# A change to a kernel

A Trainium2 kernel in raw Bass. Each change is traced through the code before it is run; then its result is given, and at the end why.

## The inputs

From the reference program:

~~~python
kernel_name = 'mk_adaln_attn_ffn_d1_seqx_r8_84e520'
~~~

The reference program's inputs, by name, type and shape:

~~~text
x: float32 [32, 32, 512]
itok_B_78_3631: int32 [32]
itok_Bx16_0_63: int32 [32, 16]
itok_B_207_1644: int32 [32]
L0_cond_log_dt: float32 [32]
L0_cond_C: float32 [32, 64, 2]
L0_cond_log_A_real: float32 [32, 64]
L0_cond_A_imag: float32 [32, 64]
L0_cond_D: float32 [32]
L0_attn_w_qkv: float32 [6144, 512]
L0_attn_w_dense: float32 [512, 4096]
L0_cond2_Wq: float32 [4096, 512]
L0_cond2_Wk: float32 [1024, 512]
L0_cond2_Wv: float32 [1024, 512]
L0_cond2_Wo: float32 [512, 4096]
L0_cond2_q_norm_w: float32 [128]
L0_cond2_k_norm_w: float32 [128]
L0_cond2_k_cache: float32 [64, 32, 8, 128]
L0_cond2_v_cache: float32 [64, 32, 8, 128]
L0_ffn_lora_A: float32 [8, 16, 512]
L0_ffn_lora_B: float32 [8, 512, 16]
L0_ffn_W: float32 [512, 512]
L0_ffn_bias: float32 [512]
L0_ffn_lora_weights: float32 [8]
~~~

## The kernel

This version passes the check below. Parts that the changes do not touch are left out, as marked.

~~~python
from contextlib import ExitStack
import numpy as np
import concourse.bass as bass
from concourse import mybir
F32 = mybir.dt.float32
F32R = mybir.dt.float32r
I32 = mybir.dt.int32
ALU = mybir.AluOpType
ACT = mybir.ActivationFunctionType
X = mybir.AxisListType.X
P = 128
B, S, E = 32, 32, 512
TOK = B * S
EC = E // P
TT = TOK // P
HALF = TOK // 2
HQ, HK, D = 32, 8, 128
G = HQ // HK
# ... lines 19 to 31 left out
    for _ in range(n - 1):
# ... lines 33 to 42 left out
ANG = 2 * I_STEPS + J_STEPS + 2
# ... lines 44 to 54 left out
C_COLS = C_PART + 1
# ... lines 56 to 74 left out
class Chain:
    def __init__(self, eng, sem):
        self.eng, self.sem, self.n = eng, sem, 0
# ... lines 78 to 83 left out
def reduce_angle(step, v, ang, k, turns, row_shift):
# ... lines 85 to 92 left out
    step(v.tensor_scalar(ang, ang, float(np.float32(3.1415925)), float(np.float32(-3.1415925)), ALU.min, ALU.max))
def accurate_exp(step, v, x, r, k, ki):
    step(v.tensor_scalar(x, x, -87.0, 88.0, ALU.max, ALU.min))
    step(v.tensor_scalar(k, x, 1.0 / float(np.log(2.0)), ROUND, ALU.mult, ALU.add))
    step(v.tensor_scalar(k, k, ROUND, None, ALU.subtract))
    step(v.scalar_tensor_tensor(out=r, in0=k, scalar=-LN2[0], in1=x, op0=ALU.mult, op1=ALU.add))
    step(v.scalar_tensor_tensor(out=r, in0=k, scalar=-LN2[1], in1=r, op0=ALU.mult, op1=ALU.add))
    step(v.tensor_scalar(x, r, EXP_TERMS[0], None, ALU.mult))
    for term in EXP_TERMS[1:]:
        step(v.scalar_tensor_tensor(out=x, in0=x, scalar=term, in1=r, op0=ALU.add, op1=ALU.mult))
# ... lines 103 to 109 stand in the diff
        sem = lambda name: ctx.enter_context(nc.semaphore(name))
        modes = sb("modes", [P, 5, B])
# ... lines 112 to 114 left out
        ang = sb("ang", [P, B, ANG])
# ... lines 116 to 141 left out
        toep_in = [sem(f"toep_in{i}") for i in range(4)]
        conv_done = sem("conv_done")
# ... lines 144 to 149 stand in the diff
        block = ctx.enter_context(nc.Block())
        @block.sync
        def _(sp):
            for i, name in enumerate(("log_dt_b", "log_A_real_t", "A_imag_t", "C_re_t", "C_im_t")):
                src = io[name]
                if i == 0:
                    sp.dma_start(modes[:, 0, :], src.partition_broadcast(P)).then_inc(par_in, 16)
                else:
                    for half in range(2):
                        sp.dma_start(modes[64 * half:64 * half + 64, i, :], src).then_inc(par_in, 16)
            sp.dma_start(skip_row[:, :], io["D"].rearrange("(o h) -> o h", o=1)).then_inc(par_in, 16)
            sp.dma_start(len_i[:, :], io["length"].partition_broadcast(P)).then_inc(par_in, 16)
            sp.dma_start(cst[:, :], io["cst"]).then_inc(cst_in, 16)
# ... lines 163 to 168 stand in the diff
            sp.wait_ge(kern_out, 32)
            def load(s_at, slot):
                win = kpad[bass.ds(s_at * (P + E) + 1, P + E - 1)]
                win = bass.AP(tensor=win.tensor, offset=win.offset, ap=[[1, P], [1, E]])
                sp.dma_start(toep[:, slot, :], win).then_inc(toep_in[slot], 16)
            for s in range(S):
                if s >= 4:
# ... lines 176 to 183 stand in the diff
            for c in range(EC):
                act.wait_ge(y_ready, S // 4)
                nc.scalar.activation(y_hi[:, c, :], y[:, c, :, :].rearrange("p b s -> p (b s)"), ACT.Copy).then_inc(hi_ready, 1)
        @block.vector
        def _(v):
# ... lines 189 to 260 left out
            for c in range(EC):
                v.wait_ge(y_ready, S // 4)
                v.wait_ge(hi_ready, c + 1)
                v.tensor_tensor(y_lo[:, c, :], y[:, c, :, :].rearrange("p b s -> p (b s)"),
                                y_hi[:, c, :].bitcast(F32), ALU.subtract).then_inc(split_done, 1)
        @block.tensor
        def _(pe):
            pe.wait_ge(coef_ready, 1)
            for h in range(S):
                last = pe.matmul(p_kern[:, h * J_STEPS:(h + 1) * J_STEPS], coef[:, h, :],
                                 ang[:, h, 2 * I_STEPS:2 * I_STEPS + J_STEPS], start=True, stop=True)
            last.then_inc(kern_done, 1)
            pe.wait_ge(u_in, 32)
            for s in range(S):
                if s % 4 == 0 and s >= 8:
                    pe.wait_ge(y_ready, s // 4 - 1)
                pe.wait_ge(toep_in[s % 4], 16 * (s // 4 + 1))
                for d in range(EC):
                    last = pe.matmul(p_conv[:, s // 4 % 2, s % 4, d:EC, :], toep[:, s % 4, d * P:(d + 1) * P],
                                     u_rev[:, 0:EC - d, s, :], start=(d == 0 and s % 4 == 0), stop=(d == EC - 1),
                                     skip_group_check=True)
                last.then_inc(conv_done, 1)
def three_pass(pe, out, a_hi, a_lo, b_hi, b_lo, start, stop):
# ... lines 284 to 299 stand in the diff
        o_lo = sb("o_lo", [P, G, TOK], F32R)
        v_nat = sb("v_nat", [P, TT, D])
# ... lines 302 to 306 left out
        p_proj = ctx.enter_context(nc.psum_tensor("p_proj", [P, 2, E], F32))
        p_score = ctx.enter_context(nc.psum_tensor("p_score", [P, 2, 4, P], F32))
        p_val = ctx.enter_context(nc.psum_tensor("p_val", [P, 4, 4, P], F32))
        ident = cst[:, C_ID:C_ID + P]
        causal = cst[:, C_CAUSAL:C_CAUSAL + S]
        w_in = sem("w_in")
        w_hi_ready = sem("w_hi_ready")
        w_lo_ready = sem("w_lo_ready")
        wd_in = sem("wd_in")
        wd_hi_ready = sem("wd_hi_ready")
        wd_lo_ready = sem("wd_lo_ready")
        proj_done = sem("proj_done")
# ... lines 319 to 324 stand in the diff
        centred = sem("centred")
        exp_done = sem("exp_done")
# ... lines 327 to 335 left out
        out_added = sem("out_added")
        NV = 2
        VT = NV * TT
        QT = 2 * (G + 1)
# ... lines 340 to 345 stand in the diff
        pick = lambda o, hf, j: o[:, :, :].rearrange("p g (hf bg j s) -> p hf j bg g s", hf=2, j=4, s=S)[:, hf, j]
# ... lines 347 to 363 stand in the diff
                sp.wait_ge(v_stored[i], 16 * VT // 2)
            def body(k, first, last):
                q_col, k_col, v_col = sp.snap(k * (G * D) + G * D), sp.snap(k * D + (HQ + 1) * D), sp.snap(k * D)
                d_row = sp.snap(k * G + G)
                if not first:
# ... lines 369 to 397 stand in the diff
            def exponentials(k, hf):
                act.wait_ge(centred, 2 * k + hf + 1)
                nc.scalar.activation(probs[:, hf, :, :], probs[:, hf, :, :], ACT.Exp).then_inc(exp_done, 1)
            def split_values(k, hf):
                act.wait_ge(val_done, 2 * k + hf + 1)
                for j in range(4):
                    nc.scalar.activation(pick(o_hi, hf, j), p_val[:, j, :, :].rearrange("p bg (g s) -> p bg g s", s=S),
                                         ACT.Copy).then_inc(o_hi_ready, 1)
            def body(k, first, last):
                for i in range(QT):
                    act.wait_ge(proj_done, k * QT + VT + i + 1)
                    hf, head = i // (G + 1), i % (G + 1)
                    if head < G:
                        to = q_t[:, hf * B // 2:(hf + 1) * B // 2, head, :]
                    else:
                        to = k_t[:, hf * HALF:(hf + 1) * HALF].rearrange("p (b s) -> p b s", s=S)
# ... lines 414 to 420 stand in the diff
                copy_turned(k, 1)
# ... lines 422 to 445 stand in the diff
                n = 2 * k + hf + 1
                v.wait_ge(scores_done, n)
# ... lines 448 to 452 left out
                v.tensor_tensor(probs[:, hf, :, :], probs[:, hf, :, :], bc(top[:, hf, :], 2, [P, B // 2, S]),
                                ALU.subtract).then_inc(centred, 1)
# ... lines 455 to 463 left out
            def add_out(k, i):
                v.wait_ge(out_done, k * OT + i + 1)
                at = x_res[:, i % EC, i // EC * HALF:(i // EC + 1) * HALF]
                v.tensor_tensor(at, at, p_proj[:, i % 2, :], ALU.add).then_inc(out_added, 1)
            def split_values(k, hf):
                for j in range(4):
                    v.wait_ge(o_hi_ready, 8 * k + 4 * hf + j + 1)
                    v.tensor_tensor(pick(o_lo, hf, j), p_val[:, j, :, :].rearrange("p bg (g s) -> p bg g s", s=S),
                                    pick(o_hi, hf, j).bitcast(F32), ALU.subtract).then_inc(o_lo_ready, 1)
            def body(k, first, last):
# ... lines 474 to 483 left out
                for i in range(EC, OT):
                    add(i)
# ... lines 486 to 504 stand in the diff
                    pe.wait_ge(wd_lo_ready, k + 1)
                if i % EC == 0:
                    pe.wait_ge(o_lo_ready, 8 * k + 4 * (i // EC) + 4)
                if i < 2 and not final:
                    pe.wait_ge(proj_taken, (k + 1) * QT + VT + QT - 1 + i)
                else:
                    pe.wait_ge(out_added, k * OT + i)
                to = slice(i % EC * P, (i % EC + 1) * P)
                at = slice(i // EC * HALF, (i // EC + 1) * HALF)
# ... lines 514 to 532 left out
            def values(k, hf, first):
# ... lines 534 to 538 left out
                for n in range(B // 2):
                    bg, j = n // 4, n % 4
                    rows = slice(S * j, S * j + S)
                    mm = pe.matmul(p_val[:, j, bg, :], v_nat[rows, hf * 4 + bg, :], probs_t[rows, hf, bg, :],
# ... lines 543 to 549 stand in the diff
                    hf, head = i // (G + 1), i % (G + 1)
                    pe.wait_ge(proj_taken, k * QT + VT + i - 1)
                    at = slice(hf * HALF, (hf + 1) * HALF)
                    m = slice(head * D, (head + 1) * D)
                    for c in range(EC):
                        last_mm = three_pass(pe, p_proj[:, i % 2, :], w_hi[:, c, m], w_lo[:, c, m],
                                             y_hi[:, c, at], y_lo[:, c, at], c == 0, c == EC - 1)
                        if c == EC - 1:
                            last_mm.then_inc(proj_done, 1)
                        if i > G + 1:
                            score(k, 0, (i - G - 2) * EC + c, first)
                if first:
                    pe.wait_ge(proj_taken, k * QT + VT + QT)
# ... lines 563 to 583 left out
            for i in range(OT):
                product_tile(HK - 1, i, lambda g: None, final=True)
def _loop(eng, start, end, body):
    with eng.Fori(start, end) as i:
# ... lines 588 to 602 stand in the diff
        ang = sb("ang3", [P, 2, TT, D // 2])
        turns = sb("turns3", [P, 2, TT, D // 2])
        norm_w = sb("norm_w", [P, 2, D])
        rot = sb("rot", [P, 2, 2, TT, D])
# ... lines 607 to 615 left out
        p_tile = ctx.enter_context(nc.psum_tensor("p_tile", [P, 4, E], F32))
        p_turn = ctx.enter_context(nc.psum_tensor("p_turn", [P, 2, 4, P], F32))
        ident = cst[:, C_ID:C_ID + P]
        len_in = sem("len_in")
        w_in = [sem(f"w3_in{i}") for i in range(2)]
# ... lines 621 to 628 stand in the diff
        tile_taken = sem("tile_taken")
        v_stored = [sem(f"v3_stored{i}") for i in range(2)]
# ... lines 631 to 647 left out
        block = ctx.enter_context(nc.Block())
        @block.sync
        def _(sp):
            for bq in range(4):
                src = io["cache_len"].rearrange("(t q) -> q t", q=4)[bq]
                sp.dma_start(len_i[S * bq:S * bq + S, :], src.partition_broadcast(S), allow_slow_non_contiguous=True).then_inc(len_in, 16)
# ... lines 654 to 664 stand in the diff
                sp.wait_ge(tile_taken, t + 1)
                sp.dma_start(v_rows[:, t % TT, t // TT * E:(t // TT + 1) * E], v_out[:, t % 2, :]).then_inc(v_stored[t % 2], 16)
            def body(m, first, last):
                cols = [sp.snap((2 * m + 2 + i) * E) for i in range(2)]
                to = [sp.snap((2 * m - 2 + i) * P) for i in range(2)]
                for i in range(PAIR):
                    if i % TT == 4 and not last:
                        load_w(2 * m + 2 + i // TT, i // TT, cols[i // TT])
                    sp.wait_ge(staged, (m - 1) * PAIR + i + 1)
                    b0 = i % TT * 4
                    sp.dma_start(qk[b0:b0 + 4, :, bass.ds(to[i // TT], P)].rearrange("b d n -> d b n"),
# ... lines 676 to 678 left out
                sp.wait_ge(stored[i], 16 * (PAIRS - 1) * PAIR // 4)
            for i in range(2):
# ... lines 681 to 691 stand in the diff
                nc.scalar.activation(v_out[:, t % 2, :], p_tile[:, t % 4, :], ACT.Copy).then_inc(tile_taken, 1)
            def normalise(m, i):
                u = (m - 1) * PAIR + i
                act.wait_ge(inv_ready, u + 1)
                for h in range(4):
                    ins = nc.scalar.activation(normed[:, i % 4, h, :], p_tile[:, i % 4, h * D:(h + 1) * D], ACT.Copy,
# ... lines 698 to 714 left out
            pairs(body, act)
            normalise(PAIRS - 1, PAIR - 1)
# ... lines 717 to 726 stand in the diff
                u = (m - 1) * PAIR + i
                pool.wait_ge(tile_taken, m * PAIR + i + 1)
                if not (isinstance(u, int) and u < 4):
                    pool.wait_ge(rotated, u - 3)
                nc.gpsimd.tensor_tensor(part_b[:, i % 4, :, :], normed[:, i % 4, :, :],
                                        bc(rot[:, key, 1, i % TT, :], 1, [P, 4, D]), ALU.mult).then_inc(b_ready, 1)
            def tiles(m, key, carried, last=False):
                for i in range(PAIR):
                    if i >= 1:
                        with_sine(m, i - 1, key)
                    elif carried:
                        with_sine(m - 1, PAIR - 1, 0)
                    if i % TT < EC and not (last and i >= TT):
                        split_lo(2 * m + 1 + i // TT, (1 + i // TT) % 2, i % TT)
            tiles(1, 1, False)
            with_sine(1, PAIR - 1, 1)
            tiles(2, 0, False)
            _loop(pool, 3, PAIRS - 1, lambda m: tiles(m, 0, True))
            tiles(PAIRS - 1, 0, True, True)
            with_sine(PAIRS - 1, PAIR - 1, 0)
        @block.vector
        def _(v):
# ... lines 749 to 764 stand in the diff
            step(v.memset(eps[:, :], EPS))
            step(v.memset(quarter[:, 0:1], 0.25))
            step(v.memset(quarter[:, 1:2], 0.0))
            for f in range(2):
                step(v.tensor_tensor(ang[:, f, :, :], bc(pos[:, :], 2, [P, TT, D // 2]),
                                     bc(cst[:, C_INVF:C_INVF + D // 2], 1, [P, TT, D // 2]), ALU.mult))
            flat = lambda a: a[:, :, :, :].rearrange("p f t d -> p f (t d)")
            reduce_angle(step, v, flat(ang), flat(turns), None, bc(quarter[:, :], 2, [P, 2, TT * D // 2]))
            v.engine_nop().then_inc(angles3, 1)
            step(v.tensor_scalar(norm_w[:, 0, :], norm_w[:, 0, :], -SCALE, None, ALU.mult))
            v.wait_ge(sines3, 1)
            for which in range(2):
                for f in range(2):
                    for hf in range(2):
                        at = slice(hf * D // 2, (hf + 1) * D // 2)
# ... lines 780 to 786 left out
            def rotate(m, i, key):
# ... lines 788 to 791 left out
                v.tensor_tensor(part_a[:, i % 4, :, :], normed[:, i % 4, :, :],
                                bc(rot[:, key, 0, i % TT, :], 1, [P, 4, D]), ALU.mult).then_inc(a_ready, 1)
                v.wait_ge(a_ready, u + 1)
                v.wait_ge(b_ready, u + 1)
                lo, hi = slice(0, D // 2), slice(D // 2, D)
                v.tensor_tensor(part_a[:, i % 4, :, lo], part_a[:, i % 4, :, lo], part_b[:, i % 4, :, hi], ALU.add).then_inc(half_rotated, 1)
                v.tensor_tensor(part_a[:, i % 4, :, hi], part_a[:, i % 4, :, hi], part_b[:, i % 4, :, lo], ALU.add).then_inc(rotated, 1)
# ... lines 799 to 805 left out
            def at(m, i, first, act_on, *more):
# ... lines 807 to 828 left out
                    rotate(PAIRS - 1, i - 2, 0)
        @block.tensor
# ... lines 831 to 838 stand in the diff
                for c in range(EC):
                    mm = three_pass(pe, p_tile[:, i % 4, :], x_hi[:, c, rows], x_lo[:, c, rows],
                                    w_hi[:, i // TT, c, :], w_lo[:, i // TT, c, :], c == 0, c == EC - 1)
                mm.then_inc(tile_done, 1)
            def turn(m, i):
                u = (m - 1) * PAIR + i
                pe.wait_ge(rotated, u + 1)
                if not (isinstance(u, int) and u < 2):
                    pe.wait_ge(staged, u - 1)
# ... lines 848 to 854 stand in the diff
                for i in range(PAIR):
                    project(m, i)
# ... lines 857 to 864 left out
def cached_attention(nc, io, cst):
    with ExitStack() as ctx:
        sb = lambda name, shape, dt=F32: ctx.enter_context(nc.sbuf_tensor(name, shape, dt))
        sem = lambda name: ctx.enter_context(nc.semaphore(name))
# ... lines 869 to 920 left out
        block = ctx.enter_context(nc.Block())
        @block.sync
        def _(sp):
            sp.dma_start(pages[:, :], io["block_table"].partition_broadcast(P)).then_inc(table_in, 16)
            sp.dma_start(len_i[:, :], io["cache_len"].partition_broadcast(P)).then_inc(table_in, 16)
            sp.wait_ge(table_in, 32)
            def store(m, slot):
                sp.wait_ge(out_ready, m * RB + (slot + 1) * HK)
                b = sp.snap(2 * m + slot) if not isinstance(m, int) else 2 * m + slot
                sp.dma_start(o_dram[bass.ds(b, 1), :, :].rearrange("o d n -> (o d) n"), outs[:, slot, :]).then_inc(out_stored[slot], 16)
            def body(m, first):
                for slot in range(2):
                    b = 2 * m + slot
                    done = kq_in[slot]
                    if not first:
                        sp.wait_ge(scores_done, (b - 1) * HK)
                    mine = qk[bass.ds(b, 1), :, :].rearrange("o d n -> (o d) n")
                    sp.dma_start(queries[:, slot, :], mine[:, KW:KW + HQ * S]).then_inc(done, 16)
                    sp.dma_start(keys[:, slot, NPP, :, :].rearrange("p h s -> p (h s)"), mine[:, 0:KW]).then_inc(done, 16)
                    for j in SP_PAGES:
                        page = sp.value_load(pages[0:1, bass.ds(b * NPP + j, 1)], min_val=0, max_val=PAGES - 1)
                        sp.dma_start(keys[:, slot, j, :, :].rearrange("p h s -> p (h s)"),
                                     k_pages[bass.ds(page, 1), :, :].rearrange("o d n -> (o d) n")).then_inc(done, 16)
                    row = sp.snap(b * S)
                    if not first:
                        store(m - 1, slot)
                    sp.dma_start(vals[0:S, slot, NPP // 4, :], v_new[bass.ds(row, S), :]).then_inc(v_new_in[slot], 16)
            both(body, sp)
            for slot in range(2):
                store(B // 2 - 1, slot)
            for slot in range(2):
                sp.wait_ge(out_stored[slot], 16 * B // 2)
        @block.gpsimd
        def _(pool):
            k_flat = k_pages.rearrange("o d n -> (o d) n")
            v_flat = v_pages.rearrange("o t n -> (o t) n")
            def gather(to, rows, source, done):
                pool.indirect_dma_start(to, None, source, bass.IndirectOffsetOnAxis(ap=rows, axis=0)).then_inc(done, 16)
# ... lines 959 to 963 left out
            def body(m, first):
                for slot in range(2):
                    b = 2 * m + slot
                    if not first:
                        pool.wait_ge(scores_done, (b - 1) * HK)
# ... lines 969 to 971 left out
                    nc.gpsimd.tensor_copy(rows_now[:, slot, :], rows[:, bass.ds(row, 1), :].rearrange("p o n -> p (o n)")).then_inc(rows_placed, 1)
# ... lines 973 to 978 left out
                    if not first:
                        pool.wait_ge(val_done, (b - 1) * HK)
# ... lines 981 to 990 left out
        def _(act):
            def exponent(m, i):
                r = m * RB + i
                act.wait_ge(masked, r + 1)
                nc.scalar.activation(probs[:, i % 2, :], probs[:, i % 2, :], ACT.Exp, bias=low[:, i % 2:i % 2 + 1],
                                     scale=-1.0, accum_out=total[:, i % 2:i % 2 + 1]).then_inc(exp_done, 1)
            def take_turned(m, i):
                r = m * RB + i
                act.wait_ge(turned, r + 1)
                if not (isinstance(r, int) and r < 2):
                    act.wait_ge(val_done, r - 1)
                nc.scalar.activation(probs_t[:, i % 2, 0:4, :], p_turn[:, 0, :, :], ACT.Copy).then_inc(main_taken, 1)
            def take_values(m, i):
                r = m * RB + i
                slot, k = i // HK, i % HK
                act.wait_ge(val_done, r + 1)
                if k == 0 and not (isinstance(m, int) and m == 0):
                    act.wait_ge(out_stored[slot], 16 * m)
                nc.scalar.activation(outs[:, slot, k * P:(k + 1) * P], p_val[:, i % 2, 0:P], ACT.Copy).then_inc(out_ready, 1)
            def body(m, first):
                for i in range(RB):
                    exponent(m, i)
                    step_of(m, i - 1, first, take_turned)
                    step_of(m, i - 2, first, take_values)
            both(body, act)
            take_turned(B // 2 - 1, RB - 1)
            take_values(B // 2 - 1, RB - 2)
            take_values(B // 2 - 1, RB - 1)
        @block.vector
        def _(v):
# ... lines 1021 to 1025 left out
            v.tensor_scalar(rows[:, :, NPP // 4:], pages_f[:, :].rearrange("p (b j) -> p b j", b=B), float(D), cst[:, C_PART:C_PART + 1], ALU.mult, ALU.add).then_inc(rows_ready, 1)
            for q in range(4):
                at = slice(S * q, S * q + S)
                v.tensor_scalar(rows[at, :, 0:NPP // 4], pages_f[at, :].rearrange("p (b n q) -> p q b n", b=B, q=4)[:, q], float(PSIZE),
                                cst[at, C_SPOS:C_SPOS + 1], ALU.mult, ALU.add).then_inc(rows_ready, 1)
# ... lines 1031 to 1057 left out
            def body(m, first):
                for i in range(RB):
                    if i % HK == 0:
                        make_mask(m, i // HK)
                        v.wait_ge(mask_ready, 2 * m + i // HK + 1)
# ... lines 1063 to 1068 left out
        def _(pe):
# ... lines 1070 to 1089 left out
            def values(m, i):
# ... lines 1091 to 1099 left out
                cols = slice(k * D, (k + 1) * D)
# ... lines 1101 to 1113 left out
def output_ffn(nc, io, cst, x_res):
    with ExitStack() as ctx:
        sb = lambda name, shape, dt=F32: ctx.enter_context(nc.sbuf_tensor(name, shape, dt))
        sem = lambda name: ctx.enter_context(nc.semaphore(name))
# ... lines 1118 to 1120 left out
        w_raw = sb("w5_raw", [P, 2, G, E])
        w_hi = sb("w5_hi", [P, 2, G, E], F32R)
        w_lo = sb("w5_lo", [P, 2, G, E], F32R)
# ... lines 1124 to 1135 left out
        w_hi_ready = sem("w5_hi_ready")
        w_lo_ready = sem("w5_lo_ready")
        out_done = sem("out5_done")
        out_added = sem("out5_added")
# ... lines 1140 to 1145 left out
        OT = 2 * EC
# ... lines 1147 to 1149 left out
        block = ctx.enter_context(nc.Block())
        @block.sync
        def _(sp):
            def body(m, first):
                for slot in range(2):
                    k = 2 * m + slot
                    oc, wr = sp.snap(k * P), sp.snap(k * G)
                    if not first:
                        sp.wait_ge(o_lo_ready, k - 1)
                        sp.wait_ge(w_lo_ready, k - 1)
                    sp.dma_start(o_raw[:, slot, :, :], o_all[:, :, bass.ds(oc, P)]).then_inc(ow_in[slot], 16)
                    sp.dma_start(w_raw[:, slot, :, :], w_o[:, bass.ds(wr, G), :]).then_inc(ow_in[slot], 16)
                if first:
                    for to, name in ((lora_a[:, :], "lora_a"), (lora_b[:, :], "lora_b_t")):
                        sp.dma_start(to, io[name]).then_inc(ffn_in, 16)
                    lw = io["lora_w"]
                    sp.dma_start(lora_c[:, :], bc(lw, 1, [LORA_N, RANK]).unsqueeze(2), allow_slow_non_contiguous=True).then_inc(ffn_in, 16)
                    sp.dma_start(w_ffn[:, :, :], io["w_ffn_t"].rearrange("(c p) n -> p c n", p=P)).then_inc(ffn_in, 16)
                    sp.dma_start(bias[:, :], io["bias"].rearrange("(c p) -> p c", p=P), allow_slow_non_contiguous=True).then_inc(ffn_in, 16)
            both(body, sp)
            rows = io["out_t"].rearrange("(c p) n -> p c n", p=P)
            for i in range(OT):
                at = slice(i % 2 * HALF, (i % 2 + 1) * HALF)
                sp.wait_ge(final_ready, i + 1)
                sp.dma_start(rows[:, i // 2, at], x_res[:, i // 2, at]).then_inc(final_out, 16)
            sp.wait_ge(final_out, 16 * OT)
        @block.scalar
        def _(act):
            def body(m, first):
                for slot in range(2):
                    k = 2 * m + slot
                    act.wait_ge(ow_in[slot], 32 * m + 32)
                    if not first:
                        act.wait_ge(out_done, OT * (k - 1))
                    nc.scalar.activation(w_hi[:, slot, :, :], w_raw[:, slot, :, :], ACT.Copy).then_inc(w_hi_ready, 1)
                    nc.scalar.activation(o_hi[:, slot, :, :], o_raw[:, slot, :, :], ACT.Copy).then_inc(o_hi_ready, 1)
            both(body, act)
        @block.gpsimd
        def _(pool):
            def body(m, first):
                for slot in range(2):
                    k = 2 * m + slot
                    pool.wait_ge(w_hi_ready, k + 1)
                    nc.gpsimd.tensor_tensor(w_lo[:, slot, :, :], w_raw[:, slot, :, :], w_hi[:, slot, :, :].bitcast(F32),
                                            ALU.subtract).then_inc(w_lo_ready, 1)
            both(body, pool)
        @block.vector
        def _(v):
            def split_o(k, slot):
                v.wait_ge(o_hi_ready, k + 1)
                v.tensor_tensor(o_lo[:, :, :], o_raw[:, slot, :, :], o_hi[:, slot, :, :].bitcast(F32),
                                ALU.subtract).then_inc(o_lo_ready, 1)
            def body(m, first):
                for slot in range(2):
                    k = 2 * m + slot
                    if not (first and slot == 0):
                        v.wait_ge(out_done, OT * k)
                    split_o(k, slot)
                    for i in range(OT):
                        v.wait_ge(out_done, OT * k + i + 1)
                        at = y3[:, i // 2, i % 2 * HALF:(i % 2 + 1) * HALF]
                        if first and slot == 0:
                            v.tensor_copy(at, p_out[:, i % 4, :]).then_inc(out_added, 1)
                        else:
                            v.tensor_tensor(at, at, p_out[:, i % 4, :], ALU.add).then_inc(out_added, 1)
# ... lines 1215 to 1221 left out
            for i in range(OT):
                v.wait_ge(ffn_done, i + 1)
                at = x_res[:, i // 2, i % 2 * HALF:(i % 2 + 1) * HALF]
# ... lines 1225 to 1227 left out
        def _(pe):
# ... lines 1229 to 1232 left out
            def body(m, first):
                for slot in range(2):
                    k = 2 * m + slot
                    pe.wait_ge(w_lo_ready, k + 1)
                    pe.wait_ge(o_lo_ready, k + 1)
                    for i in range(OT):
                        if not (first and slot == 0 and i < 4):
                            pe.wait_ge(out_added, k * OT + i - 3)
# ... lines 1241 to 1249 left out
            for i in range(OT):
                pe.wait_ge(out_added, HK * OT)
# ... lines 1252 to 1291 left out
def build(nc, io):
    io["kpad"] = nc.dram_tensor("kpad", (S * (P + E),), F32, kind="Internal").ap()
    io["v_attn"] = nc.dram_tensor("v_attn", (TOK, HK * D), F32, kind="Internal").ap()
    io["v_new"] = nc.dram_tensor("v_new", (TOK, HK * D), F32, kind="Internal").ap()
    io["qk_new"] = nc.dram_tensor("qk_new", (B, D, (HK + HQ) * S), F32, kind="Internal").ap()
    io["o_new"] = nc.dram_tensor("o_new", (B, D, HQ * S), F32, kind="Internal").ap()
    with ExitStack() as ctx:
        cst = ctx.enter_context(nc.sbuf_tensor("cst", [P, C_COLS], F32))
        x_res = ctx.enter_context(nc.sbuf_tensor("x_res", [P, EC, TOK], F32))
# ... lines 1301 to 1309 stand in the diff
    import concourse.bacc as bacc
    from concourse.bass_utils import run_bass_kernel_spmd
    nc = bacc.Bacc("TRN2", target_bir_lowering=False, num_devices=1)
    arrays, io = {}, {}
    for name, a in layouts(inputs).items():
        arrays[f"in_{name}"] = a
        io[name] = nc.dram_tensor(f"in_{name}", a.shape, mybir.dt.from_np(a.dtype), kind="ExternalInput").ap()
    io["out_t"] = nc.dram_tensor("out_t", (E, TOK), F32, kind="ExternalOutput").ap()
# ... lines 1318 to 1320 left out
~~~

## The check

Each version is built for the chip and then run in the instruction-level simulator with its race detector on. The run must end, and the outputs must be finite and agree with the reference within bounds. A version can fail by a data race, a semaphore race, a deadlock, NaN or inf, wrong values, a read of memory that it has not written, or a refusal by the build. The simulator fills memory that was never written with NaN and refuses most reads of bytes that still belong to an earlier tile.

## Change 1, to the kernel above

~~~diff
--- before.py
+++ after.py
@@ -103,7 +103,12 @@
     step(v.tensor_scalar(ki, k, 127.0, None, ALU.add))
     step(v.tensor_scalar(ki, ki, 23, None, ALU.logical_shift_left))
     step(v.scalar_tensor_tensor(out=x, in0=x, scalar=1.0, in1=ki.bitcast(F32), op0=ALU.add, op1=ALU.mult))
-def ssm_conv(nc, io, cst, x_res, y_hi, y_lo):
+class Weights:
+    def __init__(self, ctx, nc):
+        self.raw = ctx.enter_context(nc.sbuf_tensor("w_raw", [P, 2, EC, 5 * D], F32))
+        self.hi = ctx.enter_context(nc.sbuf_tensor("w_hi", [P, 2, EC, 5 * D], F32R))
+        self.lo = ctx.enter_context(nc.sbuf_tensor("w_lo", [P, 2, EC, 5 * D], F32R))
+def ssm_conv(nc, io, cst, x_res, y_hi, y_lo, weights):
     with ExitStack() as ctx:
         sb = lambda name, shape, dt=F32: ctx.enter_context(nc.sbuf_tensor(name, shape, dt))
         ps = lambda name, shape: ctx.enter_context(nc.psum_tensor(name, shape, F32))
@@ -144,6 +149,9 @@
         y_ready = sem("y_ready")
         conv_taken = sem("conv_taken")
         split_done = sem("split_done")
+        v_weights_in = sem("v_weights_in")
+        v_weights_hi = sem("v_weights_hi")
+        v_weights_lo = sem("v_weights_lo")
         hi_ready = sem("hi_ready")
         kpad = io["kpad"]
         kp_rows = kpad.rearrange("(h m) -> h m", h=S)
@@ -163,6 +171,10 @@
             sp.dma_start(u_rev[:, :, :, :].rearrange("p c s b -> p c (s b)"),
                          io["u_rev"].rearrange("(c p) n -> p c n", p=P)).then_inc(u_in, 16)
             sp.dma_start(x_res[:, :, :], io["xT"].rearrange("(c p) n -> p c n", p=P)).then_inc(u_in, 16)
+            w_qkv = io["w_qkv_t"].rearrange("(c p) n -> p c n", p=P)
+            for n in range(2):
+                at = (HQ + HK) * D + n * E
+                sp.dma_start(weights.raw[:, n, :, 0:E], w_qkv[:, :, at:at + E]).then_inc(v_weights_in, 16)
             sp.wait_ge(kern_ready, 1)
             sp.dma_start(kp_rows[:, 0:P], zeros[:, :]).then_inc(kern_out, 16)
             sp.dma_start(kp_rows[:, P:P + E].rearrange("h (i j) -> i h j", i=I_STEPS), kern[:, :, :]).then_inc(kern_out, 16)
@@ -176,8 +188,17 @@
                     sp.wait_ge(conv_done, s - 3)
                 load(s, s % 4)
             sp.wait_ge(u_in, 32)
+        @block.gpsimd
+        def _(pool):
+            for n in range(2):
+                pool.wait_ge(v_weights_hi, n + 1)
+                nc.gpsimd.tensor_tensor(weights.lo[:, n, :, 0:E], weights.raw[:, n, :, 0:E],
+                                        weights.hi[:, n, :, 0:E].bitcast(F32), ALU.subtract).then_inc(v_weights_lo, 1)
         @block.scalar
         def _(act):
+            act.wait_ge(v_weights_in, 32)
+            for n in range(2):
+                nc.scalar.activation(weights.hi[:, n, :, 0:E], weights.raw[:, n, :, 0:E], ACT.Copy).then_inc(v_weights_hi, 1)
             act.wait_ge(angles_ready, 1)
             nc.scalar.activation(mag[:, :, :], mag[:, :, :], ACT.Exp).then_inc(act_step, 1)
             nc.scalar.activation(ang[:, :, :], ang[:, :, :], ACT.Sin).then_inc(sines_ready, 1)
@@ -284,16 +305,12 @@
     pe.matmul(out, a_hi, b_hi, start=start, stop=False)
     pe.matmul(out, a_hi, b_lo, start=False, stop=False)
     return pe.matmul(out, a_lo, b_hi, start=False, stop=stop)
-def gqa(nc, io, cst, x_res, y_hi, y_lo):
+def gqa(nc, io, cst, x_res, y_hi, y_lo, weights):
     with ExitStack() as ctx:
         sb = lambda name, shape, dt=F32: ctx.enter_context(nc.sbuf_tensor(name, shape, dt))
         sem = lambda name: ctx.enter_context(nc.semaphore(name))
-        w_raw = sb("w_raw", [P, EC, 5 * D])
-        w_hi = sb("w_hi", [P, EC, 5 * D], F32R)
-        w_lo = sb("w_lo", [P, EC, 5 * D], F32R)
-        wd_raw = sb("wd_raw", [P, G, E])
-        wd_hi = sb("wd_hi", [P, G, E], F32R)
-        wd_lo = sb("wd_lo", [P, G, E], F32R)
+        w_raw, w_hi, w_lo = weights.raw[:, 0], weights.hi[:, 0], weights.lo[:, 0]
+        wd_raw, wd_hi, wd_lo = (a[:, 1, :, 0:E] for a in (weights.raw, weights.hi, weights.lo))
         q_t = sb("q_t", [P, B, G, S])
         k_t = sb("k_t", [P, TOK])
         o_hi = sb("o_hi", [P, G, TOK], F32R)
@@ -319,6 +336,9 @@
         proj_taken = sem("proj_taken")
         v_stored = [sem(f"v_stored{i}") for i in range(2)]
         v_in = sem("v_in")
+        w_next_in = sem("w_next_in")
+        x_hi_ready = sem("x_hi_ready")
+        x_lo_ready = sem("x_lo_ready")
         scores_done = sem("scores_done")
         masked = sem("masked")
         top_ready = sem("top_ready")
@@ -340,6 +360,7 @@
         OT = 2 * EC
         w_qkv = io["w_qkv_t"].rearrange("(c p) n -> p c n", p=P)
         w_dense = io["w_dense_t"].rearrange("(m p) n -> p m n", p=P)
+        w_next = io["w_vkq_t"].rearrange("(c p) n -> p c n", p=P)
         v_rows = io["v_attn"].rearrange("(t p) n -> p t n", p=P)
         heads = lambda body, eng: (body(0, True, False), _loop(eng, 1, HK - 1, lambda k: body(k, False, False)),
                                    body(HK - 1, False, True))
@@ -347,17 +368,10 @@
         block = ctx.enter_context(nc.Block())
         @block.sync
         def _(sp):
-            def load_w(n, first_col, cols, at):
-                if not (isinstance(n, int) and n == 0):
-                    sp.wait_ge(w_lo_ready, n)
-                sp.dma_start(w_raw[:, :, at:at + cols], w_qkv[:, :, bass.ds(first_col, cols)]).then_inc(w_in, 16)
-            for n in range(NV):
-                load_w(n, (HQ + HK) * D + n * E, E, 0)
+            sp.dma_start(w_raw[:, :, 0:E], w_qkv[:, :, 0:E]).then_inc(w_in, 16)
+            sp.dma_start(w_raw[:, :, E:5 * D], w_qkv[:, :, HQ * D:HQ * D + D]).then_inc(w_in, 16)
+            sp.dma_start(wd_raw[:, :, :], w_dense[:, 0:G, :]).then_inc(wd_in, 16)
             for t in range(VT):
-                if t == TT + 2:
-                    load_w(NV, 0, E, 0)
-                    sp.dma_start(w_raw[:, :, E:5 * D], w_qkv[:, :, HQ * D:HQ * D + D]).then_inc(w_in, 16)
-                    sp.dma_start(wd_raw[:, :, :], w_dense[:, 0:G, :]).then_inc(wd_in, 16)
                 sp.wait_ge(proj_taken, t + 1)
                 sp.dma_start(v_rows[:, t % TT, t // TT * E:(t // TT + 1) * E], v_out[:, t % 2, :]).then_inc(v_stored[t % 2], 16)
             for i in range(2):
@@ -369,29 +383,29 @@
                     sp.wait_ge(val_done, 2 * k)
                 sp.dma_start(v_nat[:, :, :], v_rows[:, :, bass.ds(v_col, D)]).then_inc(v_in, 16)
                 if not last:
-                    load_w(k + NV + 1, q_col, E, 0)
+                    sp.wait_ge(w_lo_ready, k + 1)
+                    sp.dma_start(w_raw[:, :, 0:E], w_qkv[:, :, bass.ds(q_col, E)]).then_inc(w_in, 16)
                     sp.dma_start(w_raw[:, :, E:5 * D], w_qkv[:, :, bass.ds(k_col, D)]).then_inc(w_in, 16)
                     sp.wait_ge(wd_lo_ready, k + 1)
                     sp.dma_start(wd_raw[:, :, :], w_dense[:, bass.ds(d_row, G), :]).then_inc(wd_in, 16)
             heads(body, sp)
+            for slot, used in ((0, w_lo_ready), (1, wd_lo_ready)):
+                sp.wait_ge(used, HK)
+                sp.dma_start(weights.raw[:, slot, :, 0:E], w_next[:, :, slot * E:(slot + 1) * E]).then_inc(w_next_in, 16)
+            sp.wait_ge(w_next_in, 32)
         @block.scalar
         def _(act):
-            def split_w(n, cols):
-                act.wait_ge(w_in, (16 * (n + 1)) if isinstance(n, int) and n < NV else 32 * n - 16 * NV + 32)
-                if not (isinstance(n, int) and n == 0):
-                    act.wait_ge(proj_done, _w_used(n))
-                nc.scalar.activation(w_hi[:, :, 0:cols], w_raw[:, :, 0:cols], ACT.Copy).then_inc(w_hi_ready, 1)
-            def _w_used(n):
-                return n * TT if isinstance(n, int) and n <= NV else (n - NV) * QT + VT
-            split_w(0, E)
+            def split_w(k):
+                act.wait_ge(w_in, 32 * k + 32)
+                act.wait_ge(proj_done, TT if isinstance(k, int) and k == 0 else k * QT + VT)
+                nc.scalar.activation(w_hi[:, :, :], w_raw[:, :, :], ACT.Copy).then_inc(w_hi_ready, 1)
             for t in range(VT):
-                if t == TT:
-                    split_w(1, E)
+                if t == TT + 1:
+                    split_w(0)
                 act.wait_ge(proj_done, t + 1)
                 if t >= 2:
                     act.wait_ge(v_stored[t % 2], 16 * (t // 2))
                 nc.scalar.activation(v_out[:, t % 2, :], p_proj[:, t % 2, :], ACT.Copy).then_inc(proj_taken, 1)
-            split_w(NV, 5 * D)
             def copy_turned(k, hf):
                 act.wait_ge(turned, 2 * k + hf + 1)
                 nc.scalar.activation(probs_t[:, hf, :, :], p_score[:, hf, :, :], ACT.Copy).then_inc(turned_taken, 1)
@@ -414,7 +428,7 @@
                     nc.scalar.activation(to, p_proj[:, i % 2, :].rearrange("p (b s) -> p b s", s=S), ACT.Copy).then_inc(proj_taken, 1)
                 exponentials(k, 0)
                 if not last:
-                    split_w(k + NV + 1, 5 * D)
+                    split_w(k + 1)
                 copy_turned(k, 0)
                 exponentials(k, 1)
                 split_values(k, 0)
@@ -422,24 +436,32 @@
                 act.wait_ge(wd_in, 16 * k + 16)
                 if not first:
                     act.wait_ge(out_done, k * OT)
+                else:
+                    act.wait_ge(proj_done, VT)
                 nc.scalar.activation(wd_hi[:, :, :], wd_raw[:, :, :], ACT.Copy).then_inc(wd_hi_ready, 1)
                 split_values(k, 1)
             heads(body, act)
+            act.wait_ge(w_next_in, 32)
+            act.wait_ge(proj_done, VT + HK * QT)
+            nc.scalar.activation(w_hi[:, :, 0:E], w_raw[:, :, 0:E], ACT.Copy).then_inc(w_hi_ready, 1)
+            for i in range(OT):
+                act.wait_ge(out_added, (HK - 1) * OT + i + 2)
+                at = slice(i // EC * HALF, (i // EC + 1) * HALF)
+                nc.scalar.activation(y_hi[:, i % EC, at], x_res[:, i % EC, at], ACT.Copy).then_inc(x_hi_ready, 1)
         @block.gpsimd
         def _(pool):
-            for n in range(NV):
-                pool.wait_ge(w_hi_ready, n + 1)
-                nc.gpsimd.tensor_tensor(w_lo[:, :, 0:E], w_raw[:, :, 0:E], w_hi[:, :, 0:E].bitcast(F32), ALU.subtract).then_inc(w_lo_ready, 1)
-            def split_lo(n):
-                pool.wait_ge(w_hi_ready, n + 1)
+            def split_lo(k):
+                pool.wait_ge(w_hi_ready, k + 1)
                 nc.gpsimd.tensor_tensor(w_lo[:, :, :], w_raw[:, :, :], w_hi[:, :, :].bitcast(F32), ALU.subtract).then_inc(w_lo_ready, 1)
-            split_lo(NV)
+            split_lo(0)
             def body(k, first, last):
                 if not last:
-                    split_lo(k + NV + 1)
+                    split_lo(k + 1)
                 pool.wait_ge(wd_hi_ready, k + 1)
                 nc.gpsimd.tensor_tensor(wd_lo[:, :, :], wd_raw[:, :, :], wd_hi[:, :, :].bitcast(F32), ALU.subtract).then_inc(wd_lo_ready, 1)
             heads(body, pool)
+            pool.wait_ge(w_hi_ready, HK + 1)
+            nc.gpsimd.tensor_tensor(w_lo[:, :, 0:E], w_raw[:, :, 0:E], w_hi[:, :, 0:E].bitcast(F32), ALU.subtract).then_inc(w_lo_ready, 1)
         @block.vector
         def _(v):
             def centre(k, hf):
@@ -486,19 +508,25 @@
                 split_values(k, 1)
             v.memset(top[:, :, :], 0.0).then_inc(out_added, 1)
             heads(body, v)
+            def split_x(i):
+                v.wait_ge(x_hi_ready, i + 1)
+                at = slice(i // EC * HALF, (i // EC + 1) * HALF)
+                v.tensor_tensor(y_lo[:, i % EC, at], x_res[:, i % EC, at], y_hi[:, i % EC, at].bitcast(F32), ALU.subtract).then_inc(x_lo_ready, 1)
             for i in range(OT):
                 add_out(HK - 1, i)
+                if i >= 1:
+                    split_x(i - 1)
+            split_x(OT - 1)
         @block.tensor
         def _(pe):
             for t in range(VT):
-                if t % TT == 0:
-                    pe.wait_ge(w_lo_ready, t // TT + 1)
                 if t >= 2:
                     pe.wait_ge(proj_taken, t - 1)
                 for c in range(EC):
                     at = slice(t % TT * P, (t % TT + 1) * P)
                     last_mm = three_pass(pe, p_proj[:, t % 2, :], y_hi[:, c, at], y_lo[:, c, at],
-                                         w_hi[:, c, 0:E], w_lo[:, c, 0:E], c == 0, c == EC - 1)
+                                         weights.hi[:, t // TT, c, 0:E], weights.lo[:, t // TT, c, 0:E],
+                                         c == 0, c == EC - 1)
                 last_mm.then_inc(proj_done, 1)
             def product_tile(k, i, among, final=False):
                 if i == 0:
@@ -543,7 +571,7 @@
                                    start=True, stop=True)
                 mm.then_inc(val_done, 1)
             def body(k, first, last):
-                pe.wait_ge(w_lo_ready, k + NV + 1)
+                pe.wait_ge(w_lo_ready, k + 1)
                 if not first:
                     pe.wait_ge(out_added, k * OT - OT + 1)
                 for i in range(QT):
@@ -588,15 +616,11 @@
         body(i)
 QKV_CHUNKS = (HQ + 2 * HK) * D // E
 LAG = 3
-def cached_qkv(nc, io, cst, x_res):
+def cached_qkv(nc, io, cst, x_hi, x_lo, weights):
     with ExitStack() as ctx:
         sb = lambda name, shape, dt=F32: ctx.enter_context(nc.sbuf_tensor(name, shape, dt))
         sem = lambda name: ctx.enter_context(nc.semaphore(name))
-        x_hi = sb("x_hi", [P, EC, TOK], F32R)
-        x_lo = sb("x_lo", [P, EC, TOK], F32R)
-        w_raw = sb("w3_raw", [P, 2, EC, E])
-        w_hi = sb("w3_hi", [P, 2, EC, E], F32R)
-        w_lo = sb("w3_lo", [P, 2, EC, E], F32R)
+        w_raw, w_hi, w_lo = (a[:, :, :, 0:E] for a in (weights.raw, weights.hi, weights.lo))
         len_i = sb("len3_i", [P, TT], I32)
         pos = sb("pos", [P, TT])
         quarter = sb("quarter", [P, 2])
@@ -621,8 +645,6 @@
         step_s = sem("rot_step")
         angles3 = sem("angles3")
         sines3 = sem("sines3")
-        x_hi_ready = sem("x_hi_ready")
-        x_lo_ready = sem("x_lo_ready")
         hi_piece = sem("hi_piece")
         lo_piece = sem("lo_piece")
         tile_done = sem("tile_done")
@@ -654,11 +676,9 @@
             sp.dma_start(norm_w[:, 0, :], io["q_norm"].partition_broadcast(P)).then_inc(len_in, 16)
             sp.dma_start(norm_w[:, 1, :], io["k_norm"].partition_broadcast(P)).then_inc(len_in, 16)
             def load_w(n, slot, col):
-                if not (isinstance(n, int) and n < 2):
-                    sp.wait_ge(lo_piece, (n - 1) * EC)
+                if not (isinstance(n, int) and n == 2):
+                    sp.wait_ge(lo_piece, (n - 2) * EC)
                 sp.dma_start(w_raw[:, slot, :, :], w_all[:, :, bass.ds(col, E)]).then_inc(w_in[slot], 16)
-            load_w(0, 0, 0)
-            load_w(1, 1, E)
             for t in range(PAIR):
                 if t % TT == 4:
                     load_w(t // TT + 2, t // TT, (t // TT + 2) * E)
@@ -681,11 +701,10 @@
                 sp.wait_ge(v_stored[i], 16 * PAIR // 2)
         @block.scalar
         def _(act):
-            for c in range(EC):
-                nc.scalar.activation(x_hi[:, c, :], x_res[:, c, :], ACT.Copy).then_inc(x_hi_ready, 1)
-            act.wait_ge(angles3, 1)
-            nc.scalar.activation(ang[:, :, :, :], ang[:, :, :, :], ACT.Sin).then_inc(sines3, 1)
             for t in range(PAIR):
+                if t == TT:
+                    act.wait_ge(angles3, 1)
+                    nc.scalar.activation(ang[:, :, :, :], ang[:, :, :, :], ACT.Sin).then_inc(sines3, 1)
                 act.wait_ge(tile_done, t + 1)
                 if t >= 2:
                     act.wait_ge(v_stored[t % 2], 16 * (t // 2))
@@ -717,10 +736,10 @@
         @block.gpsimd
         def _(pool):
             def split_lo(n, slot, c):
-                pool.wait_ge(hi_piece, n * EC + c + 1)
+                pool.wait_ge(hi_piece, (n - 1) * EC + c + 1)
                 nc.gpsimd.tensor_tensor(w_lo[:, slot, c, :], w_raw[:, slot, c, :], w_hi[:, slot, c, :].bitcast(F32),
                                         ALU.subtract).then_inc(lo_piece, 1)
-            for n in range(3):
+            for n in range(1, 3):
                 for c in range(EC):
                     split_lo(n, n % 2, c)
             def with_sine(m, i, key):
@@ -749,16 +768,12 @@
             step = Chain(v, step_s)
             def split_hi(n, slot, c):
                 if c == 0:
-                    v.wait_ge(w_in[slot], 8 * (n - slot) + 16)
-                    if not (isinstance(n, int) and n < 2):
+                    if not (isinstance(n, int) and n == 1):
+                        v.wait_ge(w_in[slot], 8 * (n - slot))
                         v.wait_ge(tile_done, (n - 1) * TT)
                 v.tensor_copy(w_hi[:, slot, c, :], w_raw[:, slot, c, :]).then_inc(hi_piece, 1)
             for c in range(EC):
-                v.wait_ge(x_hi_ready, c + 1)
-                v.tensor_tensor(x_lo[:, c, :], x_res[:, c, :], x_hi[:, c, :].bitcast(F32), ALU.subtract).then_inc(x_lo_ready, 1)
-            for n in range(2):
-                for c in range(EC):
-                    split_hi(n, n, c)
+                split_hi(1, 1, c)
             v.wait_ge(len_in, 16 * 6)
             step(v.tensor_copy(pos[:, :], len_i[:, :]))
             step(v.tensor_scalar(pos[:, :], pos[:, :], cst[:, C_SPOS:C_SPOS + 1], None, ALU.add))
@@ -831,8 +846,8 @@
         def _(pe):
             def project(m, i):
                 t = m * PAIR + i
-                if i % TT == 0:
-                    pe.wait_ge(lo_piece, (2 * m + i // TT + 1) * EC)
+                if i % TT == 0 and not (isinstance(t, int) and t == 0):
+                    pe.wait_ge(lo_piece, (2 * m + i // TT) * EC)
                 if not (isinstance(t, int) and t < 4):
                     pe.wait_ge(tile_taken, t - 3)
                 rows = slice(i % TT * P, (i % TT + 1) * P)
@@ -848,7 +863,6 @@
                 for h in range(4):
                     mm = pe.transpose(p_turn[:, i % 2, h, :], part_a[:, i % 4, h, :], ident)
                 mm.then_inc(turned, 1)
-            pe.wait_ge(x_lo_ready, EC)
             for i in range(PAIR):
                 project(0, i)
             def body(m, first, last):
@@ -1301,9 +1315,10 @@
         with ExitStack() as ctx2:
             y_hi = ctx2.enter_context(nc.sbuf_tensor("y_hi", [P, EC, TOK], F32R))
             y_lo = ctx2.enter_context(nc.sbuf_tensor("y_lo", [P, EC, TOK], F32R))
-            ssm_conv(nc, io, cst, x_res, y_hi, y_lo)
-            gqa(nc, io, cst, x_res, y_hi, y_lo)
-        cached_qkv(nc, io, cst, x_res)
+            weights = Weights(ctx2, nc)
+            ssm_conv(nc, io, cst, x_res, y_hi, y_lo, weights)
+            gqa(nc, io, cst, x_res, y_hi, y_lo, weights)
+            cached_qkv(nc, io, cst, y_hi, y_lo, weights)
         cached_attention(nc, io, cst)
         output_ffn(nc, io, cst, x_res)
 def kernel(**inputs):
~~~

### Trace

1. Hunks in order.
- `Weights`: raw/hi/lo `[P,2,EC,640]` (2·4·640·4 = 20480 B each), living in `ctx2`.
- `ssm_conv`: three semaphores, two V-weight DMAs on SP, hi split on ACT, lo split on a new Pool body.
- `gqa`: `w_*` become slot 0 and `wd_*` slot 1, V loading is removed, `split_w`/`load_w` are renumbered, and a tail fetches and splits the next weights and splits `x_res` into `y_hi`/`y_lo`.
- `cached_qkv`: takes `y_hi`/`y_lo`/weights, shifts `hi_piece`/`lo_piece` by one chunk, drops loads of chunks 0 and 1, moves Sin to `t == TT`.
- `build`: passes the object through.

2. Space. In `gqa` the old weights were 3·10240 + 3·8192 = 55296 B and are now 61440 B, so growth is 6 KiB. In `cached_qkv`, 81920 B of x and w become 32768 + 61440 = 94208 B, so growth is 12 KiB. In `ssm_conv` all 61440 B are new. Its other allocations are partly left out, so that total cannot be formed; `x_res`, `y_hi`, `y_lo` and the weights are 108 KiB before `u_rev`, `y`, `toep` and the angle buffers. A residual risk stays here.

3. V weights in `ssm_conv`. SP issues both DMAs before `sp.wait_ge(kern_ready, 1)`. ACT waits `v_weights_in, 32`, the full count of both DMAs. Could ACT waiting first stall the block? SP reaches those DMAs without waiting on ACT, so no cycle forms. Pool waits `v_weights_hi, n + 1` and subtracts. No wait on `v_weights_lo` is printed, and the PE in `gqa` begins without one. The crossing rests on the block end. The passing code crosses there as well: `y_lo` comes from VectorE with `split_done`, and the old first wait in PE, `w_lo_ready`, followed SP, ACT and Pool of `gqa` only. That end must therefore order completed engine work, and the DMAs are covered by the ACT wait.

4. `gqa` V phase. PE takes `weights.hi[:, t // TT, ...]`: slot 0 for t=0..7, slot 1 for t=8..15. SP overwrites only raw, whose readers ended in the previous block. ACT's `split_w(0)` at t=9 waits `w_in` 32 (two DMAs of 16) and `proj_done` TT=8, so the slot 0 reads are finished before hi changes; Pool's lo follows `w_hi_ready` 1. For slot 1, the first `wd_hi` write waits `proj_done, VT` = 16. Does removing the PE wait inside the V loop leave a later read bare? `pe.wait_ge(w_lo_ready, k + 1)` heads each body, and is 1 for k=0.

5. Head loop. Trip k=0: SP waits `w_lo_ready` 1, loads 32 more into `w_in`; ACT's `split_w(1)` waits 64 and `proj_done` 16+QT=26, after the last of head 0's ten tiles; Pool gives `w_lo_ready` 2. Middle k=3: SP waits 4, ACT waits `w_in` 160 and `proj_done` 4·10+16=56. Last k=7 loads no weights. Old `n = k + NV + 1` gave the same moments, with the `w_hi_ready` and `w_lo_ready` counts two higher. `wd_in` stays 16k+16 and SP's reload waits `wd_lo_ready` k+1.

6. Tail weights. Totals after the heads: `w_lo_ready` 8 and `wd_lo_ready` 8, equal to `HK`. Each lo is the last reader of its raw slot, since it follows hi, so the DMAs into raw slots 0 and 1 are free. ACT waits `w_next_in` 32, then `proj_done` 16+80=96, the total, before writing `w_hi[:, :, 0:E]`. That is the ninth `w_hi_ready`; Pool waits `HK + 1` = 9. SP waits `w_next_in` 32 too, so slot 1 raw has landed before the block ends; the Trainium skill's DMA page says only the full count shows arrival.

7. Tail x split. Is the off-by-one in `out_added` right? `v.memset(top...)` adds 1, so `add_out(7, i)` brings 1 + 56 + i + 1 = 58 + i, and ACT waits 56 + i + 2. i=0: 58; i=7: 65, the total. `at` and `i % EC` match `add_out`, and other tiles touch disjoint chunk-halves. `y_hi` and `y_lo` readers were the projections, closed by `proj_done` 96; VectorE's write to `y_lo` follows `x_hi_ready`, hence that wait. `split_x(i-1)` reads `x_res` from its own engine, but `x_hi_ready` i stands only after `out_added` for tile i-1, which orders the read.

8. Tail deadlock. PE's final tile i≥2 waits `out_added` 56+i, which is `add_out(i-2)`. VectorE runs `add_out(i)`, then `split_x(i-1)`, which needs ACT, which needs SP's DMAs, which need Pool's `wd_lo_ready` 8, which needs ACT's `body(7)`. Nothing in that chain waits on the final PE tiles beyond those already added. `split_x(i-1)` needs only `add_out(i-1)`. No cycle.

9. `cached_qkv` counts. Chunk 0 is ready at entry; slot 1 has raw only. `split_hi(1,1,c)` needs no wait; Pool waits `hi_piece` c+1 and `lo_piece` reaches 4. PE at t=8 waits 1·EC=4. n=2: `load_w` needs no wait because slot 0 raw was last read in `gqa`; `split_hi` waits `w_in[0]` 8·2=16 and `tile_done` 8. n=3: load waits `lo_piece` 4, `w_in[1]` 8·2=16. n=4: load waits 8, `w_in[0]` 32. PE for chunk n waits n·EC, the sum over chunks 1..n. All agree.

10. Moved Sin. ACT reaches t=8 after `tile_done` 8, which needs chunk 0 only, and `v_stored` from SP. VectorE reaches `angles3` without ACT, then waits `sines3`. PE t=8..11 needs `tile_taken` at most 8, already given; SP's n=3 load at t=12 needs Pool's chunk 1, whose split is independent of Sin. `split_hi(2)`'s call site is left out; its conditions need PE tiles 0..7 and SP's t=4 load only.

11. Names and operands. `w_vkq_t` columns 0 and E match the removed `load_w(0, 0, 0)` and `load_w(1, 1, E)`, if the unseen `w_all` is that tensor. Hi and lo stay F32R, every new Pool operand is in SBUF, and every view steps partitions only in dim 0.

12. Weighing. No fault is met in the printed lines. The riskiest new access is the write of `y_hi`/`y_lo` inside `gqa`, closed by `act.wait_ge(proj_done, VT + HK * QT)` and the `out_added` wait of i + 2. What remains is the unformed `ssm_conv` space total. The forecast is that the version will pass.

Verdict before the run: it passes the check (chance of passing: 86 in 100).

### Result

The version passed the check.

## Why change 1 passed

A near version failed with a semaphore race:

~~~text
SemaphoreRace: SP (I-693) increments semaphore 134:w_next_in from 16 to 32 and is not ordered after Activation (I-927)'s wait for it >= 16, which can be met by SP (I-691) (incremented it to 16) and also by this update: on hardware the wait may pass after either.
~~~

From that version to this one:

~~~diff
--- before.py
+++ after.py
@@ -442,5 +442,5 @@
                 split_values(k, 1)
             heads(body, act)
-            act.wait_ge(w_next_in, 16)
+            act.wait_ge(w_next_in, 32)
             act.wait_ge(proj_done, VT + HK * QT)
             nc.scalar.activation(w_hi[:, :, 0:E], w_raw[:, :, 0:E], ACT.Copy).then_inc(w_hi_ready, 1)
~~~

The easiest place to break is the tail of `gqa`. The SP loop issues two DMAs, one into each slot of `weights.raw`, and both end in `.then_inc(w_next_in, 16)` on one semaphore. ACT then reads slot 0 as `w_raw[:, :, 0:E]`. It needs only the first DMA, so a wait for 16 looks sufficient.

The near version had that wait. Its message says SP (I-693) raises `w_next_in` from 16 to 32 and is not ordered after Activation (I-927)'s wait for `>= 16`, which SP (I-691) or I-693's update can meet. Only the two DMAs of this loop increment `w_next_in` and ACT waits on it once, so the two SP ids are the slot 0 and slot 1 DMAs, and I-927 is the wait in front of the `w_hi` copy.

The passing version has `act.wait_ge(w_next_in, 32)`. Both increments must have arrived, so no later increment can meet the wait. The checker's rule comes from the message. The Trainium skill's DMA page gives the chip side: two DMAs in flight on one semaphore can fill each other's count, so a partial total does not show that the first landed. Slot 0 could then be split while stale; that is not run on a chip.

The other guards recount correctly: `proj_done` 96 before `w_hi` is rewritten, and `out_added` 58 + i before tile i of `x_res` is read.

The trace in hindsight. The deciding step is 6: it read both waits on `w_next_in` as 32 and named the full count as the proof of arrival, though only for SP's wait and slot 1, and it did not spell out that 16 on ACT would be ambiguous. Steps 7 and 8 closed the rest of the tail with correct counts (58 to 65 on `out_added`).

Step 2 could not form the `ssm_conv` space total; the pass settles that it fits. Step 3 inferred from passing code that the block end orders `v_weights_lo` before the projections of `gqa`; the pass supports this in the simulator only. Step 10 on `angles3` and the `split_hi(2)` call site, and step 11 on `w_all`, rested partly on left-out lines; the run is consistent with them.

To carry over. When a change prefetches several buffers by DMAs that share one semaphore, check that a consumer of even the first buffer waits for the sum of all increments except those ordered after its wait or after the increments that it counts, or that each buffer has its own semaphore.
